# Top-2 mixture-of-experts, causal self-attention, then mixture-of-experts again, with residuals

A Trainium2 kernel in raw Bass, and a series of changes to it. Each change is traced through the code, then its result is given.

The kernel handles 16 token tiles in two groups of 8 and runs a routed expert layer, causal attention and a second routed expert layer. Pool scatters normalised rows into `slots_in`, the sync engine loads 23 blocks of 128 slots per group into four `xb` buffers, and Pool gathers the results back from `slots_out`; the last group of the second expert layer goes through `numbered_slots` and `final_rows` instead. For each block the tensor engine transposes, multiplies by the w1 block and later by w2, while the scalar engine copies weights and applies Gelu and the vector engine copies `xT` and `yb` out of PSUM. `run_steps` staggers these stages over steps, partly unrolled and partly in loops of four blocks, and routing or combining work runs beside the unrolled steps. Cumulative semaphores such as `xT_copied`, `h_ready`, `y_copied` and `y_stored` order the buffers between the engines.

## The inputs

The reference program's inputs, by name, type and shape:

~~~text
L0_attn_x: float32 [4, 512, 128]
L0_attn_Qw: float32 [128, 128]
L0_attn_Kw: float32 [128, 128]
L0_attn_Vw: float32 [128, 128]
L0_ffn_router_w: float32 [8, 128]
L0_ffn_w1: float32 [8, 128, 512]
L0_ffn_w2: float32 [8, 512, 128]
~~~

## The kernel

This version passes the check below. Parts that the changes do not touch are left out, as marked.

~~~python
from contextlib import ExitStack
from itertools import chain
import concourse.bass as bass
from concourse import mybir
F32 = mybir.dt.float32
BF16 = mybir.dt.bfloat16
I32 = mybir.dt.int32
ALU = mybir.AluOpType
ACT = mybir.ActivationFunctionType
AX = mybir.AxisListType.X
P = 128
D = 128
H = 512
E = 8
TOP = 2
BATCH, SEQ = 4, 512
TILES = BATCH * SEQ // P
GROUPS = 2
GT = TILES // GROUPS
HALF = GT // 2
HC = H // P
MAX_BLOCKS = (GT * P * TOP + (P - 1) * E) // P
LAG = 3
UNROLL = 4
HEAD = LAG + UNROLL + (MAX_BLOCKS - LAG - UNROLL) % UNROLL
MIDDLE = LAG + (MAX_BLOCKS - LAG) % UNROLL
LONG_HEAD = HEAD + 2 * UNROLL
BLOCKS = GROUPS * MAX_BLOCKS
LN_EPS = 1e-5
TOPK_EPS = 1e-9
SCORE_SCALE = float(D) ** -0.5
MASKED = -3.0e38
RSQRT_MAGIC = float(0x5F3759DF)
NEWTON_STEPS = 3
def macaron(nc, x, q_w, k_w, v_w, router_w, w1, w2, out):
    with ExitStack() as ctx:
        def sb(name, shape, dt=F32):
            return ctx.enter_context(nc.sbuf_tensor(name, shape, dt))
        def sem(name):
            return ctx.enter_context(nc.semaphore(name))
        slots_in = [nc.dram_tensor(f"slots_in{g}", (MAX_BLOCKS * P, D), F32).ap() for g in range(GROUPS)]
        slots_out = [nc.dram_tensor(f"slots_out{g}", (MAX_BLOCKS * P, D), F32).ap() for g in range(GROUPS)]
        ROWS = TOP * GT * P
        final_rows = nc.dram_tensor("final_rows", (ROWS + MAX_BLOCKS * P, D), F32).ap()
        numbered_slots = nc.dram_tensor("numbered_slots", (MAX_BLOCKS * P, D + 1), F32).ap()
# ... lines 46 to 54 left out
        block_no = sb("block_no", [1, MAX_BLOCKS, E - 1])
        zeros = sb("zeros", [P, MAX_BLOCKS * D])
        numbered = sb("numbered", [P, MAX_BLOCKS, D + 1])
        xs = sb("xs", [P, TILES, D])
        xn_numbered = [sb(f"xn_numbered{k}", [P, GT, D + 1]) for k in range(TOP)]
        xn = [sb("xn0", [P, GT, D]), xn_numbered[0][:, :, 0:D]]
        stats = [sb(f"stats{g}", [P, GT, 6]) for g in range(GROUPS)]
        moments = sb("moments", [P, TILES, 2])
        var_eps, rstd, newton = sb("var_eps", [P, TILES]), sb("rstd", [P, TILES]), sb("newton", [P, TILES])
        half_bits = sb("half_bits", [P, TILES], I32)
        nT = [sb(f"nT{g}", [P, 2, HALF * P]) for g in range(GROUPS)]
        logit, shifted, expd = sb("logit", [P, GT, E]), sb("shifted", [P, GT, E]), sb("expd", [P, GT, E])
        key, logit2, work = sb("key", [P, GT, E]), sb("logit2", [P, GT, E]), sb("work", [P, GT, E])
# ... lines 68 to 70 left out
        prob1, prob2, den = sb("prob1", [P, GT]), sb("prob2", [P, GT]), sb("den", [P, GT])
        gate = [sb(f"gate{g}", [P, TOP, GT]) for g in range(GROUPS)]
        over = sb("over", [P, E, GT])
        n_blocks, last_block, first_block = sb("n_blocks", [P, E]), sb("last_block", [P, E]), sb("first_block", [P, E])
        slot = sb("slot", [P, GT, E])
        slot_f = sb("slot_f", [P, TOP, GT])
        slot_of = [sb(f"slot_of{g}", [P, TOP, GT], I32) for g in range(GROUPS)]
        past = sb("past", [1, MAX_BLOCKS, E - 1])
        expert_f = sb("expert_f", [1, MAX_BLOCKS])
        expert_at = sb("expert_at", [1, BLOCKS], I32)
        xb_numbered = [sb(f"xb_numbered{k}", [P, D + 1]) for k in range(UNROLL)]
        xb = [a[:, 0:D] for a in xb_numbered]
        row_of = sb("row_of", [P, MAX_BLOCKS], I32)
        xT = [sb(f"xT{k}", [P, P]) for k in range(UNROLL)]
        w1_block = [sb(f"w1_block{k}", [P, H]) for k in range(2)]
        act = [sb(f"act{k}", [P, H]) for k in range(2)]
        yb = [sb(f"yb{k}", [P, D]) for k in range(UNROLL)]
        y_rows = [sb(f"y_rows{g}", [P, GT, TOP, D]) for g in range(GROUPS)]
        QT, KT = [sb(f"QT{h}", [P, SEQ]) for h in range(2)], [sb(f"KT{h}", [P, SEQ]) for h in range(2)]
        V = [sb(f"V{h}", [P, HALF, D]) for h in range(2)]
        probs = [[sb(f"probs{h}{k}", [P, SEQ]) for k in range(2)] for h in range(2)]
        probs_T = [sb(f"probs_T{h}", [P, SEQ]) for h in range(2)]
        neg_max, exp_bias = sb("neg_max", [P, TILES]), sb("exp_bias", [P, TILES])
        row_sum, row_inv = sb("row_sum", [P, TILES]), sb("row_inv", [P, TILES])
        bank = [ctx.enter_context(nc.psum_tensor(f"bank{k}", [P, 512], F32)) for k in range(8)]
        xT_ps, h_ps, y_ps = bank[0:2], bank[2:4], bank[4:6]
        router_ps, route_ps = bank[6], bank[7]
        logit_ps, rank_ps = route_ps[:, 0:GT * E], route_ps[:, GT * E:2 * GT * E]
        count_ps = route_ps[:, 2 * GT * E:2 * GT * E + E]
        q_ps, k_ps, v_ps = [bank[2], bank[5]], [bank[3], bank[6]], bank[4]
        s_ps, pT_ps, o_ps = [bank[2:4], bank[5:7]], [bank[4], bank[7]], bank[0:2]
        x_in = [[sem(f"x_in{g}{h}") for h in range(2)] for g in range(GROUPS)]
        router_in, attn_w_in, w1_in, w2_in = sem("router_in"), sem("attn_w_in"), sem("w1_in"), sem("w2_in")
        consts, zeros_set = sem("consts"), sem("zeros_set")
        slots_zeroed = [sem(f"slots_zeroed{g}") for g in range(GROUPS)]
        router_T_ps, router_T_sb = sem("router_T_ps"), sem("router_T_sb")
        dve_step = sem("dve_step")
# ... lines 108 to 115 left out
        final_loaded = [sem(f"final_loaded{q}") for q in range(GT // 2)]
        scattered = [sem(f"scattered{g}") for g in range(GROUPS)]
        gathered = [[sem(f"gathered{g}_{t}") for t in range(GT)] for g in range(GROUPS)]
        x_loaded = [sem(f"x_loaded{k}") for k in range(UNROLL)]
        y_stored = [sem(f"y_stored{k}") for k in range(UNROLL)]
        xT_ready, xT_copied = sem("xT_ready"), sem("xT_copied")
        w1_copied = sem("w1_copied")
        h_ready, act_ready = sem("h_ready"), sem("act_ready")
        y_ready, y_copied = sem("y_ready"), sem("y_copied")
        def pair(name):
            return [sem(f"{name}{h}") for h in range(2)]
# ... lines 127 to 132 left out
        combined, out_stored = sem("combined"), sem("out_stored")
        block = ctx.enter_context(nc.Block())
        NORM_OF_ROUTE = [0, 1, 3, 5]
        NORM_OF_ATTEND = [2, 4]
        def nT_ps(n, h):
            return bank[6] if n == NORM_OF_ROUTE[3] else bank[h]
        def group_of_norm(n):
            return NORM_OF_ROUTE.index(n) % GROUPS if n in NORM_OF_ROUTE else NORM_OF_ATTEND.index(n)
        TRANSPOSES_BESIDE = 1
        LOGITS_BESIDE = 4
        RANKS_BESIDE = 7
        FIRST_RANKS_BESIDE = 1
        FIRST_COMBINE = MAX_BLOCKS + LAG + UNROLL
        FINAL_PACE = 5
        LAST_GROUP = 2 * BLOCKS - MAX_BLOCKS
        ALONE = 0
        def nth(c, i):
            return c + UNROLL * i
        def uses(c, i):
            return c // UNROLL + 1 + i
        def run_steps(eng, m, step, table=None, head=HEAD, middle=MIDDLE, beside=None, at_switch=None):
            base = m * BLOCKS
            def steps(first, n, i):
                more = []
                if table:
                    regs, lag = table
                    b0, b1 = max(first - lag, 0), min(first + n - lag, BLOCKS)
                    offsets = regs[:max(b1 - b0, 0)]
                    if offsets:
                        eng.load(offsets, expert_at[0:1, bass.ds(b0 + UNROLL * i, b1 - b0)])
                    more = [{b: eng.snap(reg, min_val=0, max_val=(E - 1) * H)
                             for b, reg in zip(range(b0, b1), offsets)}]
                for s in range(first, first + n):
                    last = s - BLOCKS if first >= BLOCKS else -1
                    step([L for L in range(LAG + 1) if last < L <= s], base + s, s, i, *more)
                    if beside and i is ALONE:
                        beside(s)
            def alone(first, end):
                for s in range(first, end, UNROLL):
                    steps(s, min(UNROLL, end - s), ALONE)
            def loop(first, end):
                if first < end:
                    with eng.Fori(0, (end - first) // UNROLL) as i:
                        steps(first, UNROLL, i)
            alone(0, head)
            loop(head, MAX_BLOCKS)
            if at_switch:
                at_switch()
            alone(MAX_BLOCKS, MAX_BLOCKS + middle)
            loop(MAX_BLOCKS + middle, BLOCKS)
            alone(BLOCKS, BLOCKS + LAG)
        @block.sync
        def _(sp):
# ... lines 186 to 200 left out
            def load(g, b, c, i):
                k = c % UNROLL
                last = c >= LAST_GROUP
                if c >= LAST_GROUP + UNROLL:
                    sp.wait_ge(row_known, c - LAST_GROUP + UNROLL * i - UNROLL + 1)
                elif c >= UNROLL:
                    sp.wait_ge(xT_ready, nth(c, i) - UNROLL + 1)
                here, source = (xb_numbered[k], numbered_slots) if last else (xb[k], slots_in[g])
                sp.dma_start(here[:], source[bass.ds(b * P, P), :]).then_inc(x_loaded[k], 16)
            def store(g, b, c, i):
                k = c % UNROLL
                sp.wait_ge(y_copied, nth(c, i) + 1)
                sp.dma_start(slots_out[g][bass.ds(b * P, P), :], yb[k][:]).then_inc(y_stored[k], 16)
            def expert_phase(m):
                base = m * BLOCKS
                def step(s, i):
                    for b, move in ((s + UNROLL, load), (s - LAG, store)):
                        if move is store and m == 1 and b >= MAX_BLOCKS:
                            continue
                        if 0 <= b < BLOCKS:
                            g = b // MAX_BLOCKS
                            move(g, b - g * MAX_BLOCKS + UNROLL * i, base + b, i)
                def steps(first, end):
                    for s in range(first, end):
                        step(s, ALONE)
                def loop(first, end):
                    with sp.Fori(0, (end - first) // UNROLL) as i:
                        for j in range(UNROLL):
                            step(first + j, i)
                sp.wait_ge(scattered[0], 16 * TOP * GT * (m + 1))
                for b in range(UNROLL):
                    load(0, b, base + b, ALONE)
                steps(0, HEAD)
                loop(HEAD, MAX_BLOCKS - UNROLL)
                sp.wait_ge(scattered[1], 16 * TOP * GT * (m + 1))
                steps(MAX_BLOCKS - UNROLL, MAX_BLOCKS + MIDDLE)
                loop(MAX_BLOCKS + MIDDLE, BLOCKS - UNROLL)
                steps(BLOCKS - UNROLL, BLOCKS + LAG)
# ... lines 239 to 241 left out
            def store_out(t):
                sp.wait_ge(combined, TILES + t + 2)
                sp.dma_start(o_tiles[:, t:t + 2, :], xs[:, t:t + 2, :]).then_inc(out_stored, 16)
# ... lines 245 to 250 left out
            for q in range(GT // 2):
                t = slice(2 * q, 2 * q + 2)
                part = slice(2 * q * TOP * D, 2 * (q + 1) * TOP * D)
                sp.dma_start(y_rows[1][:, t].rearrange("p t k d -> p (t k d)"),
                             final_tiles[:, part]).then_inc(final_loaded[q], 16)
# ... lines 256 to 259 left out
        def _(pool):
            pool.memset(zeros[:], 0.0).then_inc(zeros_set, 1)
            pool.memset(ident[:], 0.0).then_inc(consts, 1)
            pool.memset(ident16[:], 0.0).then_inc(consts, 1)
# ... lines 264 to 273 left out
                               pattern=[[-1, P]], channel_multiplier=1).then_inc(consts, 1)
            pool.iota(rev_e[:], [[-1, E]], base=E, channel_multiplier=0,
                      allow_small_or_imprecise_dtypes=True).then_inc(consts, 1)
            pool.iota(block_floor[:], [[0, E], [P, GT]], base=0, channel_multiplier=0,
                      allow_small_or_imprecise_dtypes=True).then_inc(consts, 1)
            pool.iota(block_no[:], [[1, MAX_BLOCKS], [0, E - 1]], base=0, channel_multiplier=0,
                      allow_small_or_imprecise_dtypes=True).then_inc(consts, 1)
            for k in range(TOP):
                pool.iota(xn_numbered[k][:, :, D], [[TOP, GT]], base=k, channel_multiplier=TOP * GT,
                          allow_small_or_imprecise_dtypes=True).then_inc(consts, 1)
            pool.wait_ge(zeros_set, 1)
            for g in range(GROUPS):
                pool.dma_start(slots_in[g].rearrange("(p n) d -> p (n d)", p=P), zeros[:]).then_inc(slots_zeroed[g], 16)
            pool.memset(numbered[:], 0.0).then_inc(numbered_set, 1)
            pool.wait_ge(numbered_set, 1)
            pool.iota(numbered[:, :, D], [[1, MAX_BLOCKS]], base=ROWS, channel_multiplier=MAX_BLOCKS,
                      allow_small_or_imprecise_dtypes=True).then_inc(numbered_set, 1)
            def scatter(r):
                g = r % GROUPS
                if r < GROUPS:
                    pool.wait_ge(slots_zeroed[g], 16)
                pool.wait_ge(slotted, r + 1)
                for t in range(GT):
                    for k in range(TOP):
                        here, rows = slots_in[g], xn[g][:, t, :]
                        if r == 3:
                            here, rows = numbered_slots, xn_numbered[k][:, t, :]
                        pool.indirect_dma_start(
                            here, bass.IndirectOffsetOnAxis(ap=slot_of[g][:, k, t:t + 1], axis=0),
                            rows, None).then_inc(scattered[g], 16)
            def gather(p):
                g = p % GROUPS
                for k in range(UNROLL):
                    done = len([G for G in range((p + 1) * MAX_BLOCKS) if G % UNROLL == k])
                    pool.wait_ge(y_stored[k], 16 * done)
                for t in range(GT):
                    for k in range(TOP):
                        pool.indirect_dma_start(
                            y_rows[g][:, t, k, :], None, slots_out[g],
                            bass.IndirectOffsetOnAxis(ap=slot_of[g][:, k, t:t + 1], axis=0)
                        ).then_inc(gathered[g][t], 16)
                        yield
            def store_final(b):
                G = BLOCKS + MAX_BLOCKS + b
                pool.wait_ge(row_known, b + 1)
                pool.wait_ge(y_copied, G + 1)
                pool.indirect_dma_start(
                    final_rows, bass.IndirectOffsetOnAxis(ap=row_of[:, b:b + 1], axis=0),
                    yb[G % UNROLL][:], None).then_inc(final_stored[b % UNROLL], 16)
            scatter(0)
            scatter(1)
            pool.wait_ge(numbered_set, 2)
            pool.dma_start(numbered_slots.rearrange("(p n) d -> p n d", p=P), numbered[:]).then_inc(slots_numbered, 16)
            for p in range(GROUPS):
                for _ in gather(p):
                    pass
            scatter(2)
            pool.wait_ge(slots_numbered, 16)
            pool.wait_ge(second_copied, GT // 2)
            scatter(3)
            returning = gather(2)
            assert len([b for b in range(MAX_BLOCKS) if b % FINAL_PACE]) >= TOP * GT
            for b in range(MAX_BLOCKS):
                store_final(b)
                if b % FINAL_PACE:
                    next(returning, None)
        @block.scalar
        def _(sc):
            def copy_nT(n, h):
                g, idx = group_of_norm(n), 2 * n + h
                sc.wait_ge(nT_written, idx + 1)
                nc.scalar.copy(nT[g][:, h, :], nT_ps(n, h)[:]).then_inc(nT_copied, 1)
            def exp_logits(r):
                sc.wait_ge(shifted_ready, r + 1)
                nc.scalar.activation(expd[:], shifted[:], ACT.Exp).then_inc(expd_ready, 1)
            offset_regs = [sc.alloc_register(f"offset_act{n}") for n in range(UNROLL)]
            def expert_step(stages, c, s, i, offset):
                if 1 in stages:
                    G, k = nth(c - 1, i), (c - 1) % 2
                    if c - 1 >= 2:
                        sc.wait_ge(h_ready, G - 1)
                    nc.scalar.copy(w1_block[k][:], w1_sb[:, bass.ds(offset[s - 1], H)]).then_inc(w1_copied, 1)
                if 2 in stages:
                    G, k = nth(c - 2, i), (c - 2) % 2
                    sc.wait_ge(h_ready, G + 1)
                    if c - 2 >= 2:
                        sc.wait_ge(y_ready, G - 1)
                    nc.scalar.activation(act[k][:], h_ps[k][:], ACT.Gelu).then_inc(act_ready, 1)
            def expert_phase(m, **beside):
                sc.wait_ge(routed, GROUPS * m + 1)
                run_steps(sc, m, expert_step, table=(offset_regs, 1),
                          at_switch=lambda: sc.wait_ge(routed, GROUPS * (m + 1)), **beside)
            def project(a):
                for h in range(2):
                    sc.wait_ge(q_written[h], a + 1)
                    nc.scalar.copy(QT[h][:], q_ps[h][:]).then_inc(q_copied[h], 1)
                    sc.wait_ge(v_written[h], a + 1)
                    nc.scalar.copy(V[h][:].rearrange("p t d -> p (t d)"), v_ps[:]).then_inc(v_copied[h], 1)
            def attend(a):
                def soften(i, h):
                    n, t, w = HALF * a + i, GT * a + HALF * h + i, (i + 1) * P
                    sc.wait_ge(bias_ready[h], n + 1)
                    if n >= 2:
                        sc.wait_ge(pT_written[h], n - 1)
                    nc.scalar.activation(probs[h][n % 2][:, 0:w], s_ps[h][n % 2][:, 0:w], ACT.Exp,
                                         bias=exp_bias[:, t:t + 1], scale=SCORE_SCALE,
                                         accum_out=row_sum[:, t:t + 1]).then_inc(exped[h], 1)
                def copy_pT(i, h):
                    n, w = HALF * a + i, (i + 1) * P
                    sc.wait_ge(pT_written[h], n + 1)
                    if n:
                        sc.wait_ge(o_written[h], n)
                    nc.scalar.copy(probs_T[h][:, 0:w], pT_ps[h][:, 0:w]).then_inc(pT_copied[h], 1)
                units = [(i, h) for i in range(HALF) for h in range(2)]
# ... lines 388 to 393 left out
            def copy_both(n):
                copy_nT(n, 0)
                copy_nT(n, 1)
            sc.wait_ge(router_T_ps, 1)
            nc.scalar.copy(router_T[:], router_ps[:, 0:E]).then_inc(router_T_sb, 1)
            copy_both(NORM_OF_ROUTE[0])
            exp_logits(0)
            copy_both(NORM_OF_ROUTE[1])
            exp_logits(1)
            sc.wait_ge(w1_in, 16 * E // 2)
            expert_phase(0)
            copy_both(NORM_OF_ATTEND[0])
# ... lines 406 to 412 left out
            def route_last(s):
                if s == TRANSPOSES_BESIDE:
                    copy_nT(NORM_OF_ROUTE[3], 0)
                if s == TRANSPOSES_BESIDE + 1:
                    copy_nT(NORM_OF_ROUTE[3], 1)
                q = s - TRANSPOSES_BESIDE - 2
                if 0 <= q < GT // 2:
                    pair_of_tiles = slice(2 * q, 2 * q + 2)
                    nc.scalar.copy(xn_numbered[1][:, pair_of_tiles, 0:D],
                                   xn[1][:, pair_of_tiles, :]).then_inc(second_copied, 1)
# ... lines 423 to 425 left out
        def _(dve):
# ... lines 427 to 430 left out
            def then(ins):
                ins.then_inc(dve_step, 1)
                steps[0] += 1
                dve.wait_ge(dve_step, steps[0])
                return ins
            def aggregate():
                if unaggregated:
                    t, count = unaggregated.pop()
                    dve.wait_ge(counted, count)
                    return v.bn_aggr(moments[:, t, :], stats[t // GT][:, t % GT, :])
            def tile_stats(t):
                v.bn_stats(stats[t // GT][:, t % GT, :], xs[:, t, :]).then_inc(counted, 1)
                counts[0] += 1
                aggregate()
                unaggregated.append((t, counts[0]))
            ln_work = var_eps, half_bits, rstd, newton
            def normalise(*norms):
                tiles = [(n, t) for n in norms for t in range(GT)]
                then(aggregate())
                first = GT * group_of_norm(norms[0])
                var_eps, half_bits, rstd, newton = (a[:, first:first + len(tiles)] for a in ln_work)
                then(v.tensor_scalar(var_eps, moments[:, first:first + len(tiles), 1], LN_EPS, None, ALU.add))
                then(v.tensor_scalar(half_bits, var_eps.bitcast(I32), 1, None, ALU.logical_shift_right))
                then(v.tensor_scalar(rstd.bitcast(I32), half_bits, -1.0, RSQRT_MAGIC, ALU.mult, ALU.add))
                yield
                for k in range(NEWTON_STEPS):
                    if k == 2:
                        yield
                    then(v.tensor_tensor(newton, rstd, rstd, ALU.mult))
                    then(v.scalar_tensor_tensor(newton, newton, -0.5, var_eps, ALU.mult, ALU.mult))
                    then(v.scalar_tensor_tensor(rstd, newton, 1.5, rstd, ALU.add, ALU.mult))
                for j, (n, t) in enumerate(tiles):
                    if j and j % HALF == 0:
                        yield
                    g = group_of_norm(n)
                    v.tensor_scalar(xn[g][:, t, :], xs[:, g * GT + t, :], moments[:, g * GT + t, 0:1], rstd[:, j:j + 1],
                                    ALU.subtract, ALU.mult).then_inc(normed, 1)
                dve.wait_ge(normed, (norms[-1] + 1) * GT)
                yield
            def per_tile(a):
                return a[:].unsqueeze(2).to_broadcast([P, GT, E])
            def pick_top(scores, chosen):
                then(v.tensor_tensor(key[:], scores[:], per_tile(top), ALU.is_equal))
                then(v.tensor_tensor(key[:], key[:], rev_e[:].unsqueeze(1).to_broadcast([P, GT, E]), ALU.mult))
                then(v.tensor_reduce(best[:], key[:], AX, ALU.max))
                then(v.tensor_tensor(chosen[:], key[:], per_tile(best), ALU.is_equal))
            def route(r):
# ... lines 478 to 509 left out
                then(v.tensor_reduce(expert_f[:], past[:], AX, ALU.add))
                v.tensor_scalar(expert_at[:, g * MAX_BLOCKS:(g + 1) * MAX_BLOCKS], expert_f[:], float(H), None,
                                ALU.mult).then_inc(routed, 1)
                dve.wait_ge(routed, r + 1)
                yield
            def gates(r):
                g = r % GROUPS
                dve.wait_ge(expd_ready, r + 1)
                then(v.tensor_reduce(den[:], expd[:], AX, ALU.add))
# ... lines 519 to 528 left out
            def rest(pieces):
                for _ in pieces:
                    pass
            def expert_step(stages, c, s, i):
                m = (c - s) // BLOCKS
                if 0 in stages:
                    G, k = nth(c, i), c % UNROLL
                    dve.wait_ge(xT_ready, G + 1)
                    if c >= UNROLL:
                        dve.wait_ge(h_ready, G - UNROLL + 1)
                    v.tensor_copy(xT[k][:], xT_ps[c % 2][:, 0:P]).then_inc(xT_copied, 1)
                    b = s - MAX_BLOCKS
                    if m == 1 and b >= 0:
                        v.tensor_copy(row_of[:, b:b + 1], xb_numbered[k][:, D:D + 1]).then_inc(row_known, 1)
                if 3 in stages:
                    c3 = c - 3
                    G, k = nth(c3, i), c3 % UNROLL
                    dve.wait_ge(y_ready, G + 1)
                    b = s - LAG - MAX_BLOCKS
                    if m == 1 and b >= UNROLL:
                        dve.wait_ge(final_stored[b % UNROLL], 16 * (b // UNROLL + i))
                    elif c3 >= UNROLL:
                        dve.wait_ge(y_stored[k], 16 * (uses(c3, i) - 1))
                    v.tensor_copy(yb[k][:], y_ps[c3 % 2][:, 0:D]).then_inc(y_copied, 1)
            def combine(p, tiles):
                g = p % GROUPS
                for k in range(TOP):
                    for n, t in enumerate(tiles):
                        tile = xs[:, g * GT + t, :]
                        if k:
                            dve.wait_ge(dve_step, steps[0] - len(tiles) + n + 1)
                        elif p == 3:
                            dve.wait_ge(final_loaded[t // 2], 16)
                        else:
                            dve.wait_ge(gathered[g][t], 16 * TOP * (p // GROUPS + 1))
                        add = v.scalar_tensor_tensor(tile, y_rows[g][:, t, k, :], gate[g][:, k, t:t + 1], tile,
                                                     ALU.mult, ALU.add)
# ... lines 566 to 568 left out
            def combine_and_count(p, tiles):
                combine(p, tiles)
                for t in tiles:
                    dve.wait_ge(combined, p * GT + t + 1)
                    tile_stats(p * GT + t)
            def pair_of(q):
                return range(2 * q, 2 * q + 2)
            def copy_keys(a):
                for h in range(2):
                    dve.wait_ge(k_written[h], a + 1)
                    v.tensor_copy(KT[h][:], k_ps[h][:]).then_inc(k_copied[h], 1)
            def attend(a, beside):
                def maxima(i, h):
                    n, t, w = HALF * a + i, GT * a + HALF * h + i, (i + 1) * P
                    dve.wait_ge(scored[h], n + 1)
                    then(v.reduce_max(neg_max[:, t:t + 1], s_ps[h][n % 2][:, 0:w], AX, negate=True))
                    v.tensor_scalar(exp_bias[:, t:t + 1], neg_max[:, t:t + 1], SCORE_SCALE, None,
                                    ALU.mult).then_inc(bias_ready[h], 1)
                def finish(i, h):
                    n, t = HALF * a + i, GT * a + HALF * h + i
                    dve.wait_ge(exped[h], n + 1)
                    then(v.reciprocal(row_inv[:, t:t + 1], row_sum[:, t:t + 1]))
                    dve.wait_ge(o_written[h], n + 1)
                    v.scalar_tensor_tensor(xs[:, t, :], o_ps[h][:, 0:D], row_inv[:, t:t + 1],
                                           xs[:, t, :], ALU.mult, ALU.add).then_inc(attended[h], 1)
                    beside(2 * i + h)
                    dve.wait_ge(attended[h], n + 1)
                    tile_stats(t)
# ... lines 597 to 608 left out
            rest(normalise(NORM_OF_ROUTE[0]))
            rest(route(0))
            rest(gates(0))
            for t in range(GT):
                if t % HALF == 0:
                    dve.wait_ge(x_in[1][t // HALF], 16)
                tile_stats(GT + t)
            rest(normalise(NORM_OF_ROUTE[1]))
            pieces = chain(route(1), gates(1))
            next(pieces)
            next(pieces)
            def beside_first(s):
                q, odd = divmod(s - FIRST_COMBINE, 2)
                if s < MAX_BLOCKS:
                    next(pieces, None)
                elif s == MAX_BLOCKS:
                    rest(pieces)
                    dve.wait_ge(scattered[0], 16 * TOP * GT)
                elif q >= GT // 2:
                    next(norm_pieces, None)
                elif q >= 0 and odd:
                    combine_and_count(0, pair_of(q))
            norm_pieces = normalise(NORM_OF_ATTEND[0])
            run_steps(dve, 0, expert_step, head=LONG_HEAD, middle=MAX_BLOCKS, beside=beside_first)
            rest(norm_pieces)
            copy_keys(0)
            attend(0, lambda u: combine_and_count(1, pair_of(u // 2 - 1)) if u in (2, 4, 6) else None)
            combine_and_count(1, pair_of(3))
            dve.wait_ge(scattered[1], 16 * TOP * GT)
            rest(normalise(NORM_OF_ROUTE[2], NORM_OF_ATTEND[1]))
            rest(route(2))
            copy_keys(1)
            attend(1, lambda u: None)
            pieces = chain(normalise(NORM_OF_ROUTE[3]), gates(2), iter([None]), route(3))
            for _ in range(3):
                next(pieces)
            def beside_last(s):
                q, r = divmod(s - (MAX_BLOCKS + LAG - 2) - 2 * FINAL_PACE, FINAL_PACE)
                if s < MAX_BLOCKS:
                    next(pieces, None)
                elif 0 <= q < GT // 2 and r == 0:
                    combine(2, pair_of(q))
                    combined_pairs.append(q)
# ... lines 652 to 655 left out
            for q in range(GT // 2):
                combine(3, pair_of(q))
        @block.tensor
        def _(pe):
            offset_regs = [pe.alloc_register(f"offset_pe{n}") for n in range(UNROLL)]
            def transpose_normed(n, h):
                g, idx = group_of_norm(n), 2 * n + h
                if idx >= 2:
                    pe.wait_ge(nT_copied, idx - 1)
                if n == NORM_OF_ROUTE[3] and h:
                    pe.wait_ge(nT_copied, idx)
                for t in range(HALF):
                    pe.wait_ge(normed, n * GT + h * HALF + t + 1)
                    mm = nc.tensor.transpose(nT_ps(n, h)[:, t * P:(t + 1) * P], xn[g][:, h * HALF + t, :], ident[:])
                mm.then_inc(nT_written, 1)
            def transpose_both(n):
                transpose_normed(n, 0)
                transpose_normed(n, 1)
            def logits(r):
                g, n = r % GROUPS, NORM_OF_ROUTE[r]
                if r:
                    pe.wait_ge(routed, r)
                for h in range(2):
                    pe.wait_ge(nT_copied, 2 * n + h + 1)
                    for t in range(HALF):
                        c = (h * HALF + t) * E
                        mm = nc.tensor.matmul(logit_ps[:, c:c + E], nT[g][:, h, t * P:(t + 1) * P], router_T[:],
                                              start=True, stop=True)
                mm.then_inc(logits_ready, 1)
            def ranks(r):
                pe.wait_ge(picked_ready, r + 1)
                flat = picked16[:].rearrange("p t e -> p (t e)")
                nc.tensor.matmul(rank_ps, before16[:], flat, start=True, stop=True, skip_group_check=True)
                for k in range(1, GT):
                    nc.tensor.matmul(rank_ps[:, k * E:GT * E], ones16[:], flat[:, 0:(GT - k) * E],
                                     start=False, stop=True, skip_group_check=True)
                for t in range(GT):
                    mm = nc.tensor.matmul(count_ps, ones16[:], picked16[:, t, :], start=(t == 0), stop=(t == GT - 1))
                mm.then_inc(ranked, 1)
            def expert_phase(m, **beside):
                def step(stages, c, s, i, offset):
                    if 0 in stages:
                        G, k = nth(c, i), c % 2
                        pe.wait_ge(x_loaded[c % UNROLL], 16 * uses(c, i))
                        if c >= 2:
                            pe.wait_ge(xT_copied, G - 1)
                        nc.tensor.transpose(xT_ps[k][:, 0:P], xb[c % UNROLL][:], ident[:]).then_inc(xT_ready, 1)
                    if 2 in stages:
                        c2 = c - 2
                        G, k = nth(c2, i), c2 % 2
                        pe.wait_ge(xT_copied, G + 1)
                        pe.wait_ge(w1_copied, G + 1)
                        if c2 >= 2:
                            pe.wait_ge(act_ready, G - 1)
                        for q in range(HC):
                            mm = nc.tensor.matmul(h_ps[k][:, q * P:(q + 1) * P], w1_block[k][:, q * P:(q + 1) * P],
                                                  xT[c2 % UNROLL][:], start=True, stop=True)
                        mm.then_inc(h_ready, 1)
                    if 3 in stages:
                        c3 = c - 3
                        G, k = nth(c3, i), c3 % 2
                        at = offset[s - 3]
                        pe.wait_ge(act_ready, G + 1)
                        if c3 >= 2:
                            pe.wait_ge(y_copied, G - 1)
                        for q in range(HC):
                            mm = nc.tensor.matmul(y_ps[k][:, 0:D], act[k][:, q * P:(q + 1) * P],
                                                  w2_sb[:, bass.ds(at + q * D, D)], start=(q == 0), stop=(q == HC - 1))
                        mm.then_inc(y_ready, 1)
                pe.wait_ge(routed, GROUPS * m + 1)
                run_steps(pe, m, step, table=(offset_regs, LAG),
                          at_switch=lambda: pe.wait_ge(routed, GROUPS * (m + 1)), **beside)
            def project(a, h, between=lambda: None):
                pe.wait_ge(nT_copied, 2 * NORM_OF_ATTEND[a] + h + 1)
                x_T = nT[a][:, h, :]
                nc.tensor.matmul(q_ps[h][:], qw[:], x_T, start=True, stop=True).then_inc(q_written[h], 1)
                nc.tensor.matmul(k_ps[h][:], kw[:], x_T, start=True, stop=True).then_inc(k_written[h], 1)
                between()
                if h:
                    pe.wait_ge(v_copied[0], a + 1)
                for t in range(HALF):
                    mm = nc.tensor.matmul(v_ps[:, t * D:(t + 1) * D], x_T[:, t * P:(t + 1) * P], vw[:],
                                          start=True, stop=True)
                mm.then_inc(v_written[h], 1)
            def attend(a):
                def score(i, h):
                    n, w = HALF * a + i, (i + 1) * P
                    if i >= 2:
                        pe.wait_ge(exped[h], n - 1)
                    bank_s = s_ps[h][n % 2]
                    nc.tensor.matmul(bank_s[:, 0:w], QT[h][:, i * P:w], KT[h][:, 0:w], start=True, stop=True,
                                     skip_group_check=True)
                    nc.tensor.matmul(bank_s[:, i * P:w], ident16[:], causal16[:], start=False, stop=True,
                                     skip_group_check=True).then_inc(scored[h], 1)
                def transpose_probs(i, h):
                    n = HALF * a + i
                    pe.wait_ge(exped[h], n + 1)
                    if i:
                        pe.wait_ge(pT_copied[h], n)
                    for j in range(i + 1):
                        mm = nc.tensor.transpose(pT_ps[h][:, j * P:(j + 1) * P],
                                                 probs[h][n % 2][:, j * P:(j + 1) * P], ident[:])
                    mm.then_inc(pT_written[h], 1)
                def mix(i, h):
                    n = HALF * a + i
                    pe.wait_ge(pT_copied[h], n + 1)
                    if i:
                        pe.wait_ge(attended[h], n)
                    for j in range(i + 1):
                        mm = nc.tensor.matmul(o_ps[h][:, 0:D], probs_T[h][:, j * P:(j + 1) * P], V[h][:, j, :],
                                              start=(j == 0), stop=(j == i))
                    mm.then_inc(o_written[h], 1)
                for h in range(2):
                    pe.wait_ge(q_copied[h], a + 1)
# ... lines 770 to 782 left out
            pe.wait_ge(router_in, 16)
            nc.tensor.transpose(router_ps[:, 0:E], router_rows[:], ident[0:E, 0:E]).then_inc(router_T_ps, 1)
            pe.wait_ge(router_T_sb, 1)
            transpose_both(NORM_OF_ROUTE[0])
# ... lines 787 to 791 left out
            expert_phase(0, beside=lambda s: ranks(1) if s == FIRST_RANKS_BESIDE else None)
            pe.wait_ge(y_copied, BLOCKS)
            pe.wait_ge(attn_w_in, 48)
            transpose_both(NORM_OF_ATTEND[0])
# ... lines 796 to 809 left out
            def route_last(s):
                if s == TRANSPOSES_BESIDE:
                    transpose_normed(NORM_OF_ROUTE[3], 0)
                if s == TRANSPOSES_BESIDE + 1:
                    transpose_normed(NORM_OF_ROUTE[3], 1)
                if s == LOGITS_BESIDE:
                    logits(3)
                if s == RANKS_BESIDE:
                    ranks(3)
            expert_phase(1, head=LONG_HEAD, beside=route_last)
_INS = ['L0_attn_x', 'L0_attn_Qw', 'L0_attn_Kw', 'L0_attn_Vw', 'L0_ffn_router_w', 'L0_ffn_w1', 'L0_ffn_w2']
def kernel(**inputs):
# ... lines 822 to 827 left out
    for name in _INS:
        a = _np.ascontiguousarray(inputs[name])
        arrays[f"in_{name}"] = a
        args.append(nc.dram_tensor(f"in_{name}", a.shape, _mybir.dt.from_np(a.dtype), kind="ExternalInput").ap())
    out = nc.dram_tensor("out", inputs['L0_attn_x'].shape, _mybir.dt.float32, kind="ExternalOutput").ap()
# ... lines 833 to 836 left out
~~~

## The check

Each version is built for the chip and then run in the instruction-level simulator with its race detector on. The run must end, and the outputs must be finite and agree with the reference within bounds. A version can fail by a data race (a PSUM bank conflict among them), a semaphore race, a deadlock, NaN or inf, wrong values, a read of memory that it has not written, or a refusal by the build. The simulator fills memory that was never written with NaN and refuses most reads of bytes that still belong to an earlier tile.

## Change 1, to the kernel above

~~~diff
--- before.py
+++ after.py
@@ -283,7 +283,7 @@
                           allow_small_or_imprecise_dtypes=True).then_inc(consts, 1)
             pool.wait_ge(zeros_set, 1)
             for g in range(GROUPS):
-                pool.dma_start(slots_in[g].rearrange("(p n) d -> p (n d)", p=P), zeros[:]).then_inc(slots_zeroed[g], 16)
+                pass
             pool.memset(numbered[:], 0.0).then_inc(numbered_set, 1)
             pool.wait_ge(numbered_set, 1)
             pool.iota(numbered[:, :, D], [[1, MAX_BLOCKS]], base=ROWS, channel_multiplier=MAX_BLOCKS,
~~~

The change removes the two DMAs that fill `slots_in` from `zeros` and raise `slots_zeroed`, and leaves `scatter` as it was. Two things are to be checked: whether every `slots_zeroed[g]` still reaches the 16 that `scatter` awaits for `r < GROUPS`, and whether every row of `slots_in` that `load` brings into `xb` has been written beforehand.

The deleted statement carried `.then_inc(slots_zeroed[g], 16)`, and the loop body is now `pass`, so both counts stay at 0. On the Pool queue `scatter(0)` still executes `pool.wait_ge(slots_zeroed[g], 16)` ahead of its first `indirect_dma_start`: 0 against 16. No scatter is issued, and `scattered[0]` stays at 0.

`slots_in[0]` has 23 * 128 = 2944 rows. One scatter is 8 * 2 DMAs of 128 rows, 2048 in all, so at least 896 rows that `load` would bring in are unwritten. This second fault is not reached, because every load stands behind `sp.wait_ge(scattered[0], 16 * TOP * GT * (m + 1))`, which asks for 256 in the first phase.

The stall spreads from there. Without a load `x_loaded[0]` stays at 0, and the tensor engine's first expert transpose waits for 16. The vector engine then waits for `xT_ready` at 1. The scalar engine makes two `w1_block` copies and waits for `h_ready` at 1. All of them depend on Pool, and Pool waits for an increment whose instruction is gone.

Verdict: it deadlocks.

Result: the version deadlocked.

~~~text
DeadlockException: Deadlock detected!
simulate(): machine quiescent with 53 timeline(s) still parked — deadlock:
  core 0 I-1114: parked on SemWait { wait: SyncWait { sync_type: semaphore, id: 166, ant_name: Some("h_ready"), wait_mode: sem_ge_imm, wait_value: Some(1), wait_reg: None }, receive_overhead_ns: 8 }
  core 0 I-2039: parked on SemWait { wait: SyncWait { sync_type: semaphore, id: 163, ant_name: Some("xT_ready"), wait_mode: sem_ge_imm, wait_value: Some(1), wait_reg: None }, receive_overhead_ns: 7 }
  core 0 I-2040: parked on DeviceAcquire { device: Engine { engine: DVE, component: WAIT_STAGE }, role: OTHER, parts: DeviceParts { mask: 65535, mode: 0 } }
  core 0 I-2042: parked on DeviceAcquire { device: Engine { engine: DVE, component: WAIT_STAGE }, role: OTHER, parts: DeviceParts { mask: 65535, mode: 0 } }
[cut]
~~~

## Change 2, to the kernel above

~~~diff
--- before.py
+++ after.py
@@ -82,8 +82,8 @@
         xb = [a[:, 0:D] for a in xb_numbered]
         row_of = sb("row_of", [P, MAX_BLOCKS], I32)
         xT = [sb(f"xT{k}", [P, P]) for k in range(UNROLL)]
-        w1_block = [sb(f"w1_block{k}", [P, H]) for k in range(2)]
-        act = [sb(f"act{k}", [P, H]) for k in range(2)]
+        w1_block = [sb(f"w1_block{k}", [P, H]) for k in range(UNROLL)]
+        act = [sb(f"act{k}", [P, H]) for k in range(UNROLL)]
         yb = [sb(f"yb{k}", [P, D]) for k in range(UNROLL)]
         y_rows = [sb(f"y_rows{g}", [P, GT, TOP, D]) for g in range(GROUPS)]
         QT, KT = [sb(f"QT{h}", [P, SEQ]) for h in range(2)], [sb(f"KT{h}", [P, SEQ]) for h in range(2)]
@@ -349,16 +349,16 @@
             offset_regs = [sc.alloc_register(f"offset_act{n}") for n in range(UNROLL)]
             def expert_step(stages, c, s, i, offset):
                 if 1 in stages:
-                    G, k = nth(c - 1, i), (c - 1) % 2
-                    if c - 1 >= 2:
-                        sc.wait_ge(h_ready, G - 1)
+                    G, k = nth(c - 1, i), (c - 1) % UNROLL
+                    if c - 1 >= UNROLL:
+                        sc.wait_ge(h_ready, G - UNROLL + 1)
                     nc.scalar.copy(w1_block[k][:], w1_sb[:, bass.ds(offset[s - 1], H)]).then_inc(w1_copied, 1)
                 if 2 in stages:
-                    G, k = nth(c - 2, i), (c - 2) % 2
+                    G, k = nth(c - 2, i), (c - 2) % UNROLL
                     sc.wait_ge(h_ready, G + 1)
-                    if c - 2 >= 2:
-                        sc.wait_ge(y_ready, G - 1)
-                    nc.scalar.activation(act[k][:], h_ps[k][:], ACT.Gelu).then_inc(act_ready, 1)
+                    if c - 2 >= UNROLL:
+                        sc.wait_ge(y_ready, G - UNROLL + 1)
+                    nc.scalar.activation(act[k][:], h_ps[(c - 2) % 2][:], ACT.Gelu).then_inc(act_ready, 1)
             def expert_phase(m, **beside):
                 sc.wait_ge(routed, GROUPS * m + 1)
                 run_steps(sc, m, expert_step, table=(offset_regs, 1),
@@ -540,8 +540,8 @@
                     b = s - MAX_BLOCKS
                     if m == 1 and b >= 0:
                         v.tensor_copy(row_of[:, b:b + 1], xb_numbered[k][:, D:D + 1]).then_inc(row_known, 1)
-                if 3 in stages:
-                    c3 = c - 3
+                if LAG in stages:
+                    c3 = c - LAG
                     G, k = nth(c3, i), c3 % UNROLL
                     dve.wait_ge(y_ready, G + 1)
                     b = s - LAG - MAX_BLOCKS
@@ -708,18 +708,19 @@
                         if c2 >= 2:
                             pe.wait_ge(act_ready, G - 1)
                         for q in range(HC):
-                            mm = nc.tensor.matmul(h_ps[k][:, q * P:(q + 1) * P], w1_block[k][:, q * P:(q + 1) * P],
+                            mm = nc.tensor.matmul(h_ps[k][:, q * P:(q + 1) * P],
+                                                  w1_block[c2 % UNROLL][:, q * P:(q + 1) * P],
                                                   xT[c2 % UNROLL][:], start=True, stop=True)
                         mm.then_inc(h_ready, 1)
-                    if 3 in stages:
-                        c3 = c - 3
+                    if LAG in stages:
+                        c3 = c - LAG
                         G, k = nth(c3, i), c3 % 2
-                        at = offset[s - 3]
+                        at = offset[s - LAG]
                         pe.wait_ge(act_ready, G + 1)
                         if c3 >= 2:
                             pe.wait_ge(y_copied, G - 1)
                         for q in range(HC):
-                            mm = nc.tensor.matmul(y_ps[k][:, 0:D], act[k][:, q * P:(q + 1) * P],
+                            mm = nc.tensor.matmul(y_ps[k][:, 0:D], act[c3 % UNROLL][:, q * P:(q + 1) * P],
                                                   w2_sb[:, bass.ds(at + q * D, D)], start=(q == 0), stop=(q == HC - 1))
                         mm.then_inc(y_ready, 1)
                 pe.wait_ge(routed, GROUPS * m + 1)
~~~

The change deepens `w1_block` and `act` from two buffers to `UNROLL`, loosens the scalar engine's waits to match, and writes the last stage as `LAG`. Two things are to be checked: whether the new `h_ready` and `y_ready` counts cover the last matmul that read the buffer being rewritten, and whether writer and reader pick the same `w1_block`, `act` and `h_ps` buffer for each block.

`h_ready` rises once per block, on the last of its four `h_ps` matmuls, and the Trainium skill's TensorE page states that matmuls complete in program order. For block G the scalar engine awaits `h_ready` at G - 3, so blocks 0 to G - 4 are finished, and G - 4 is the previous user of `w1_block[G % 4]`. `y_ready` at G - 3 covers block G - 4's reads of `act[G % 4]` in the same way. Only blocks 0 to 3, the first users, skip the waits. Each count is two below the former G - 1, so no wait asks for work further ahead.

The writer's `(c - 1) % UNROLL` and the reader's `c2 % UNROLL` are both the block number mod 4, and so are `(c - 2) % UNROLL` and `c3 % UNROLL`. A loop trip adds 4 in `nth`, which keeps the residue.

`h_ps` keeps two banks: the matmuls write bank `c2 % 2`, Gelu reads `h_ps[(c - 2) % 2]`, and `pe.wait_ge(act_ready, G - 1)` delays the refill until block G - 2 is read. With `LAG` at 3, `LAG in stages` selects the same stage.

Verdict: it passes the check.

Result: the version passed the check.

## Change 3, on top of change 2

~~~diff
--- before.py
+++ after.py
@@ -20,7 +20,7 @@
 HALF = GT // 2
 HC = H // P
 MAX_BLOCKS = (GT * P * TOP + (P - 1) * E) // P
-LAG = 3
+LAG = 4
 UNROLL = 4
 HEAD = LAG + UNROLL + (MAX_BLOCKS - LAG - UNROLL) % UNROLL
 MIDDLE = LAG + (MAX_BLOCKS - LAG) % UNROLL
@@ -540,8 +540,8 @@
                     b = s - MAX_BLOCKS
                     if m == 1 and b >= 0:
                         v.tensor_copy(row_of[:, b:b + 1], xb_numbered[k][:, D:D + 1]).then_inc(row_known, 1)
-                if LAG in stages:
-                    c3 = c - LAG
+                if 3 in stages:
+                    c3 = c - 3
                     G, k = nth(c3, i), c3 % UNROLL
                     dve.wait_ge(y_ready, G + 1)
                     b = s - LAG - MAX_BLOCKS
~~~

The change raises `LAG` from 3 to 4, which moves the tensor engine's output matmul one step later, and sets the vector engine's copy into `yb` at stage 3. Two things are to be checked: whether `b = s - LAG - MAX_BLOCKS` selects the wait that guards the `yb[k]` being written, and whether each `y_ready` count awaited at stage 3 is reachable without later vector-engine work.

Stage 3 copies block `c3 = c - 3`, while `b = s - LAG - MAX_BLOCKS` subtracts 4. In the second phase at s = 30, c3 is 73, block 4 of the group starting at `LAST_GROUP` = 69, but b is 3. So `b >= UNROLL` fails and the `elif` awaits `y_stored[1]` at 16 * (uses(73) - 1) = 288. The sync engine stores blocks 1, 5, ..., 65 from `yb[1]`: 17 stores, 272. Block 69 meets `if move is store and m == 1 and b >= MAX_BLOCKS` and is skipped, so the 18th store never comes.

For `y_ready` the tensor engine multiplies block 73 at c = 77. That step needs `xT_copied` at 76 and `y_copied` at 72; the vector engine has already given 77 and 73. This place holds.

The vector engine is stuck before its copy. Pool's `store_final(4)` waits for `y_copied` at 74, and the transpose of block 79 waits for `xT_copied` at 78, both owed by the vector engine. One step later b would also name `final_stored[0]` for `yb[2]`, whose store raises `final_stored[1]`; that step is not reached.

Verdict: it deadlocks.

Result: the version deadlocked.

~~~text
DeadlockException: Deadlock detected!
simulate(): machine quiescent with 8 timeline(s) still parked — deadlock:
  The program has branches, so an instruction said to be still to come may never run.
  Core 0: DVE is stuck at I-3379 (TensorCopy, kernel.py:552): y_stored1 (Sem160) is 272 and must be >= 288. Everything found on this core that adds to it has run; SP I-542 (DMACopy, kernel.py:213) is the last in program order.
  Core 0: PE is stuck at I-6382 (Matmult, kernel.py:702): xT_copied (Sem164) is 77 and must be >= 78. DVE I-3382 (TensorCopy, kernel.py:539) would add 1, but comes 2 instructions after I-3379, where DVE is stuck; 14 more instructions would add to it.
[cut]
~~~

## Change 4, to the kernel above

~~~diff
--- before.py
+++ after.py
@@ -142,7 +142,7 @@
         LOGITS_BESIDE = 4
         RANKS_BESIDE = 7
         FIRST_RANKS_BESIDE = 1
-        FIRST_COMBINE = MAX_BLOCKS + LAG + UNROLL
+        FIRST_COMBINE = MAX_BLOCKS + LAG + 6
         FINAL_PACE = 5
         LAST_GROUP = 2 * BLOCKS - MAX_BLOCKS
         ALONE = 0
@@ -288,26 +288,30 @@
             pool.wait_ge(numbered_set, 1)
             pool.iota(numbered[:, :, D], [[1, MAX_BLOCKS]], base=ROWS, channel_multiplier=MAX_BLOCKS,
                       allow_small_or_imprecise_dtypes=True).then_inc(numbered_set, 1)
-            def scatter(r):
+            def scatter(r, pace_from=None):
                 g = r % GROUPS
                 if r < GROUPS:
                     pool.wait_ge(slots_zeroed[g], 16)
                 pool.wait_ge(slotted, r + 1)
                 for t in range(GT):
                     for k in range(TOP):
+                        if pace_from is not None:
+                            pool.wait_ge(xT_copied, pace_from + TOP * t + k + 1)
                         here, rows = slots_in[g], xn[g][:, t, :]
                         if r == 3:
                             here, rows = numbered_slots, xn_numbered[k][:, t, :]
                         pool.indirect_dma_start(
                             here, bass.IndirectOffsetOnAxis(ap=slot_of[g][:, k, t:t + 1], axis=0),
                             rows, None).then_inc(scattered[g], 16)
-            def gather(p):
+            def gather(p, pace_from=None):
                 g = p % GROUPS
                 for k in range(UNROLL):
                     done = len([G for G in range((p + 1) * MAX_BLOCKS) if G % UNROLL == k])
                     pool.wait_ge(y_stored[k], 16 * done)
                 for t in range(GT):
                     for k in range(TOP):
+                        if pace_from is not None:
+                            pool.wait_ge(xT_copied, pace_from + TOP * t + k + 1)
                         pool.indirect_dma_start(
                             y_rows[g][:, t, k, :], None, slots_out[g],
                             bass.IndirectOffsetOnAxis(ap=slot_of[g][:, k, t:t + 1], axis=0)
@@ -321,16 +325,17 @@
                     final_rows, bass.IndirectOffsetOnAxis(ap=row_of[:, b:b + 1], axis=0),
                     yb[G % UNROLL][:], None).then_inc(final_stored[b % UNROLL], 16)
             scatter(0)
-            scatter(1)
+            scatter(1, pace_from=0)
             pool.wait_ge(numbered_set, 2)
             pool.dma_start(numbered_slots.rearrange("(p n) d -> p n d", p=P), numbered[:]).then_inc(slots_numbered, 16)
-            for p in range(GROUPS):
-                for _ in gather(p):
-                    pass
+            for _ in gather(0, pace_from=MAX_BLOCKS + LAG):
+                pass
+            for _ in gather(1):
+                pass
             scatter(2)
             pool.wait_ge(slots_numbered, 16)
             pool.wait_ge(second_copied, GT // 2)
-            scatter(3)
+            scatter(3, pace_from=BLOCKS)
             returning = gather(2)
             assert len([b for b in range(MAX_BLOCKS) if b % FINAL_PACE]) >= TOP * GT
             for b in range(MAX_BLOCKS):
@@ -618,7 +623,7 @@
             next(pieces)
             next(pieces)
             def beside_first(s):
-                q, odd = divmod(s - FIRST_COMBINE, 2)
+                q, r = divmod(s - FIRST_COMBINE, 4)
                 if s < MAX_BLOCKS:
                     next(pieces, None)
                 elif s == MAX_BLOCKS:
@@ -626,7 +631,7 @@
                     dve.wait_ge(scattered[0], 16 * TOP * GT)
                 elif q >= GT // 2:
                     next(norm_pieces, None)
-                elif q >= 0 and odd:
+                elif q >= 0 and r == 0:
                     combine_and_count(0, pair_of(q))
             norm_pieces = normalise(NORM_OF_ATTEND[0])
             run_steps(dve, 0, expert_step, head=LONG_HEAD, middle=MAX_BLOCKS, beside=beside_first)
~~~

The change paces `scatter(1)`, `gather(0)` and `scatter(3)` by counts of `xT_copied`, and starts the first combines later with four steps between them. Two things are to be checked: whether the vector engine raises each count that `gather(0)` awaits before its own wait on the matching `gathered[0][t]`, and whether both paced scatters need only blocks that can be loaded before the sync engine waits on `scattered[1]`.

`gather(0)` awaits `xT_copied` at 26 + 2t + k + 1, so both transfers of tile t can go once the count is 28 + 2t. The vector engine brings the count to s + 1 in stage 0 of step s, and `beside_first(s)` follows the step. `combine_and_count(0, pair_of(q))` runs at s = 32 + 4q, with the count at 33 + 4q; its later tile, 2q + 1, needs 30 + 4q. For the four pairs that is 33, 37, 41, 45 against 30, 34, 38, 42. The `y_stored` waits of `gather(0)` concern blocks 0 to 22, whose last `yb` copy is at step 25.

`scatter(1)` asks for at most 16, blocks 0 to 15, and `scatter(3)` for at most 62, blocks 46 to 61. The sync engine loads four blocks first and block s + 4 in step s, up to s = 18. So 23 blocks of the phase are requested before `sp.wait_ge(scattered[1], 16 * TOP * GT * (m + 1))`. They come from `slots_in[0]`, filled by the unpaced `scatter(0)` or `scatter(2)` earlier on Pool. The sixteen copies therefore do not depend on the scatter that waits for them, and both scatters finish.

Verdict: it passes the check.

Result: the version passed the check.

## Change 5, on top of change 2

~~~diff
--- before.py
+++ after.py
@@ -20,7 +20,7 @@
 HALF = GT // 2
 HC = H // P
 MAX_BLOCKS = (GT * P * TOP + (P - 1) * E) // P
-LAG = 3
+LAG = 4
 UNROLL = 4
 HEAD = LAG + UNROLL + (MAX_BLOCKS - LAG - UNROLL) % UNROLL
 MIDDLE = LAG + (MAX_BLOCKS - LAG) % UNROLL
@@ -283,15 +283,13 @@
                           allow_small_or_imprecise_dtypes=True).then_inc(consts, 1)
             pool.wait_ge(zeros_set, 1)
             for g in range(GROUPS):
-                pool.dma_start(slots_in[g].rearrange("(p n) d -> p (n d)", p=P), zeros[:]).then_inc(slots_zeroed[g], 16)
+                pass
             pool.memset(numbered[:], 0.0).then_inc(numbered_set, 1)
             pool.wait_ge(numbered_set, 1)
             pool.iota(numbered[:, :, D], [[1, MAX_BLOCKS]], base=ROWS, channel_multiplier=MAX_BLOCKS,
                       allow_small_or_imprecise_dtypes=True).then_inc(numbered_set, 1)
             def scatter(r):
                 g = r % GROUPS
-                if r < GROUPS:
-                    pool.wait_ge(slots_zeroed[g], 16)
                 pool.wait_ge(slotted, r + 1)
                 for t in range(GT):
                     for k in range(TOP):
~~~

The change raises `LAG` to 4 for all engines and removes both the zeroing DMAs into `slots_in` and the `slots_zeroed` wait in `scatter`. Two things are to be checked: whether every row of `slots_in` that `load` reads into `xb` has been written by then, and whether stages, loop bounds and the guards on `act`, `w1_block` and `yb` name the same blocks on every engine at the new `LAG`.

One scatter issues `GT` * `TOP` = 16 indirect DMAs of 128 rows, so `scatter(0)` writes at most 2048 rows of `slots_in[0]`. The tensor has 23 * 128 = 2944 rows, and the deleted DMA from `zeros` covered them all. `load` knows no padding: it copies rows b * P to b * P + 127 for each b from 0 to 22. The `slots_zeroed` wait is gone too, so Pool proceeds, `scattered[0]` reaches 256 and the loads start. At least 896 of the rows they read were never written, and the simulator holds NaN there. Nothing else in the kernel makes those rows finite.

For `LAG` at 4, `run_steps` gives stages 0 to 4. The tensor and vector engines both take block `c - LAG`, and the sync engine stores block s - `LAG`. `HEAD` is 11 and `MIDDLE` 7, leaving `run_steps` loops of 12 and 16 steps by default and sync-engine loops of 8 and 12, whole multiples of 4. `s - LAG - MAX_BLOCKS` equals c3 - 69, the right `yb` guard, and the `act` and `w1_block` guards count blocks. This place holds; the unwritten rows alone put NaN in what `load` reads.

Verdict: it produces NaN or inf.

Result: the version produced NaN or inf.

~~~text
NonfiniteError: slots_in0 has 768 nan elements, 4.6875%
~~~
